# A change to a kernel

A Trainium2 kernel in raw Bass. Each change is traced through the code before it is run; then its result is given, and at the end why.

## The inputs

From the reference program:

~~~python
kernel_name = 'mk_hybrid_d1_jaxref_r8_07a818'
~~~

The reference program's inputs, by name, type and shape:

~~~text
L0_attn_a_hidden_states: float32 [4, 512, 128]
L0_attn_a_W_in: float32 [512, 128]
L0_attn_a_conv_w: float32 [256, 1, 4]
L0_attn_a_conv_b: float32 [256]
L0_attn_a_W_x: float32 [40, 256]
L0_attn_a_W_dt: float32 [256, 8]
L0_attn_a_b_dt: float32 [256]
L0_attn_a_W_out: float32 [128, 256]
L0_attn_a_A_log: float32 [256, 16]
L0_attn_a_D: float32 [256]
L0_attn_b_Wq: float32 [128, 1024]
L0_attn_b_Wkv: float32 [128, 2048]
L0_attn_b_pre_proj: float32 [16, 16]
L0_attn_b_mem_k: float32 [16, 16, 64]
L0_attn_b_mem_v: float32 [16, 16, 64]
L0_attn_b_Wout: float32 [1024, 128]
L0_attn_b_bout: float32 [128]
L0_ffn_Wqkv: float32 [6, 128, 3072]
L0_ffn_q_scale: float32 [6, 64]
L0_ffn_k_scale: float32 [6, 64]
L0_ffn_Wo: float32 [6, 1024, 128]
L0_ffn_ln_g: float32 [6, 128]
L0_ffn_ln_b: float32 [6, 128]
L0_ffn_W1: float32 [6, 128, 682]
L0_ffn_b1: float32 [6, 682]
L0_ffn_W2: float32 [6, 341, 128]
L0_ffn_b2: float32 [6, 128]
~~~

## The kernel

This version passes the check below. Parts that the changes do not touch are left out, as marked.

~~~python
from contextlib import ExitStack
import concourse.bass as bass
import numpy as np
from concourse import mybir
ALU = mybir.AluOpType
ACT = mybir.ActivationFunctionType
AX_X = mybir.AxisListType.X
F32 = mybir.dt.float32
BF16 = mybir.dt.bfloat16
U32 = mybir.dt.uint32
ds = bass.ds
P = 128
B, N, D = 4, 512, 128
H, DH = 16, 64
INNER = H * DH
WIN = 32
DEPTH = LAYERS = 6
HID = 341
PAD = WIN + 1
ROW = PAD + N
TILES = N // P
LT = B * TILES
PAIRS = H // 2
WPT = P // WIN
# ... lines 25 to 35 left out
HCH = [(0, 128), (128, 128), (256, 85)]
def rotary_tables():
    half = np.arange(0, DH, 2, dtype=np.float32)
# ... lines 39 to 44 left out
    scale = base[None, :] ** power[:, None]
    scale = np.concatenate([scale, scale], -1).astype(np.float32)
# ... lines 47 to 97 left out
def ln_scalar(act, k, s, dst, base):
    for b in range(B + 1):
# ... lines 100 to 104 left out
        if b >= 1:
# ... lines 106 to 108 left out
            act.activation(k.ln_std[:, (b - 1) % 2, :], k.psum[:, 2 + (b - 1) % 2, 0:P], ACT.Sqrt,
                           bias=k.eps[:, 0:1]).then_inc(s["ln_sd"], 1)
def ln_vector(dve, k, s, src, dst, base, gain=None, shift=None):
    for stage in range(LN_STAGES):
# ... lines 113 to 117 left out
        if 0 <= b < B:
            std = k.ln_std[:, b % 2, :]
# ... lines 120 to 128 left out
def norm_phase(k, phase):
# ... lines 130 to 132 left out
    with ExitStack() as ctx:
        s = names(ctx, phase, nc, *LN_SEMS)
        k.ln_sq = ctx.enter_context(nc.sbuf_tensor(f"{phase}_ln_sq", [P, 2, N], F32))
        k.ln_std = ctx.enter_context(nc.sbuf_tensor(f"{phase}_ln_std", [P, 2, P], F32))
# ... lines 137 to 146 left out
def load_phase(k, a):
# ... lines 148 to 150 left out
    with ExitStack() as ctx:
# ... lines 152 to 167 left out
        def _(pool):
# ... lines 169 to 181 left out
            band = k.mask_f[:, 0:2 * WIN]
            pool.wait_ge(s["built"], 1 + 7)
            pool.memset(band, 0.0).then_inc(s["built"], 1)
            for w in range(WPT):
                rows = slice(WIN * w, WIN * (w + 1))
                part = k.mask_f[rows, 0:2 * WIN]
# ... lines 188 to 262 left out
STACK = LAYERS * LT
V_DMAS = 10 * 16
EXP_LN = "natural_log_exp_and_others"
def ffn_stack(k, a, phase):
    nc = k.nc
# ... lines 268 to 274 stand in the diff
                  "ff_in", "ff_mean", "ff_centred", "ff_squared", "ff_var", "ff_x", "ff_logged", "ff_y", "ff_polish", "ff_rstd", "ff_wide", "ff_scaled",
                  "ff_gained", "gate_full", "gate_evac", "val_full", "val_evac", "out_full", "out_evac", "scrap")
        def sb(name, shape, dt=F32):
            return ctx.enter_context(nc.sbuf_tensor(f"{phase}_{name}", shape, dt))
        wqkv = sb("wqkv", [P, 3 * INNER])
        wo = sb("wo", [P, PAIRS, D])
        w1 = sb("w1", [P, 2 * HID])
        w2 = sb("w2", [P, 3, D])
        rot = sb("rot", [P, 4, TILES, DH])
# ... lines 284 to 290 stand in the diff
        qT = sb("qT", [P, PAIRS, P])
        kT = sb("kT", [P, PAIRS, 2, WIN + 2 * P])
        v_tok = sb("v_tok", [P, 2, 2, PAIRS, DH])
        v2 = sb("v2", [P, 2, WPT, 2, PAIRS, DH])
        prob = sb("prob", [P, H, 2 * WIN])
        probT = sb("probT", [P, PAIRS, P])
        top = sb("top", [P, H])
        den = sb("den", [P, H])
        rden = sb("rden", [P, H])
        o_tok = sb("o_tok", [P, H, DH])
        oT = sb("oT", [P, PAIRS, P])
        wo_sb = sb("wo_sb", [P, P])
        xn = sb("xn", [P, N])
        ffsq = sb("ffsq", [P, N])
        ffn = sb("ffn", [P, 5, P])
        std = sb("std", [P, P])
        gate = sb("gate", [P, 2, N])
        hid = sb("hid", [P, 3, N])
        psum = k.psum
        qk_bank = psum[:, 0:2, :].rearrange("p a n -> p (a n)").rearrange("p (h e) -> p h e", e=DH)
        sc_bank = psum[:, 4:6, :].rearrange("p a n -> p (a n)").rearrange("p (h w) -> p h w", w=2 * WIN)
        T0, T1, F0, F1 = 2, 3, 6, 7
        def v_sem(slot):
            return s["v_in_even"] if slot == 0 else s["v_in_odd"]
        def v_count(t, j):
            return V_DMAS * (t // 2 + 1 if isinstance(t, int) else (t - j % 2) // 2 + 1)
        def on(g, lag):
            return not isinstance(g, int) or 0 <= g - lag < STACK
        def through(g, lag):
            return min(g - lag, STACK - 1) + 1 if isinstance(g, int) else g - lag + 1
        def wait(eng, sem, count):
            if not isinstance(count, int) or count > 0:
                eng.wait_ge(s[sem], 1 + count)
        def wait_apart(eng, sem, count):
            if not isinstance(count, int) or count > 0:
# ... lines 326 to 337 stand in the diff
                def spread_v(t, slot):
                    v_in = v_sem(slot)
                    wait_apart(sp, "v0_evac", t + 1)
                    wait_apart(sp, "v1_evac", t + 1)
                    wait_apart(sp, "pv_done", t - 1)
                    for par in range(2):
                        r0 = DH * par
                        sp.dma_start(v2[r0:r0 + WIN, slot, 0, par, :, :], v_tok[P - WIN:P, 1 - slot, par, :, :]).then_inc(v_in, 16)
                        sp.dma_start(v2[r0 + WIN:r0 + 2 * WIN, slot, 0, par, :, :], v_tok[0:WIN, slot, par, :, :]).then_inc(v_in, 16)
                        for w in range(1, WPT):
                            sp.dma_start(v2[r0:r0 + 2 * WIN, slot, w, par, :, :], v_tok[WIN * (w - 1):WIN * (w + 1), slot, par, :, :]).then_inc(v_in, 16)
                def layer(L):
                    row = lambda x, c0, c1: x[L:L + 1, :, c0:c1] if isinstance(L, int) else x[ds(L, 1), :, c0:c1]
                    flat = lambda x: x.rearrange("l p n -> p (l n)")
                    wait_apart(sp, "k_full", LT * L)
                    sp.dma_start(wqkv[:, INNER:2 * INNER], flat(row(a["Wqkv"], INNER, 2 * INNER))).then_inc(s["wk_in"], 16)
                    wait_apart(sp, "v1_full", LT * L)
                    sp.dma_start(wqkv[:, 2 * INNER:3 * INNER], flat(row(a["Wqkv"], 2 * INNER, 3 * INNER))).then_inc(s["wv_in"], 16)
                    wait_apart(sp, "q_full", LT * L)
                    sp.dma_start(wqkv[:, 0:INNER], flat(row(a["Wqkv"], 0, INNER))).then_inc(s["wq_in"], 16)
                    for t in range(LT):
                        spread_v(LT * L + t, t % 2)
                        if t == 2:
                            wait_apart(sp, "wo_full", LT * L)
                            sp.dma_start(wo[:, :, :], row(a["Wo"], 0, D).rearrange("l (c p) d -> p (l c) d", p=P)).then_inc(s["wo_in"], 16)
                        if t == 6:
# ... lines 364 to 374 left out
                for sem in ("wk_in", "wv_in", "wq_in", "wo_in", "w1_in"):
# ... lines 376 to 380 left out
            def _(pe):
                def turn(bank, src, heads0, sem):
                    for c in range(4):
                        h = heads0 + 2 * c
                        last = pe.transpose(psum[:, bank, c * P:(c + 1) * P], src[:, h:h + 2, :].rearrange("p h e -> p (h e)"), k.ident[:, :])
                    last.then_inc(s[sem], 1)
                def step(L, b, j, g, ff):
                    f = None if ff is None else B * ff[0] + ff[1]
                    first = b == 0 and j == 0
                    def project(which, sem):
                        for n in range(2):
                            last = pe.matmul(psum[:, n, :], xs[:, j % 2, :], wqkv[:, INNER * which + 512 * n:INNER * which + 512 * (n + 1)], start=True, stop=True)
                        last.then_inc(s[sem], 1)
                    def free_v1():
                        wait(pe, "v1_evac", through(g, 1))
                        if f is not None:
                            wait(pe, *(("out_evac", f), ("ff_x", f + 1), ("ff_scaled", f + 1), ("val_evac", 3 * f + 3))[j])
                    def gated(c):
                        h0, m = HCH[c]
# ... lines 400 to 404 left out
                            wait(pe, "ff_gained", f + 1)
                        wait(pe, "gate_evac", n)
                        pe.matmul(psum[0:m, F0, :], w1[:, HID + h0:HID + h0 + m], xn[:, :], start=True, stop=True).then_inc(s["gate_full"], 1)
                        if c == 0:
                            wait(pe, "v1_evac", through(g, 0))
# ... lines 410 to 492 stand in the diff
                                pe.wait_ge(s["wo_in"], 1 + 16 * (L + 1))
                            wait(pe, "v0_evac", through(g, 0))
                            wait(pe, "wo_evac", through(g, 4))
                            if f is not None and j == 2:
                                wait(pe, "gate_evac", 3 * f + 3)
                            for n in range(2):
                                wait(pe, f"ot{n}_evac", through(g, 3))
# ... lines 500 to 539 stand in the diff
                groups(pe, group)
            @block.scalar
            def _(act):
                def copy(out, src):
                    return act.activation(out, src, ACT.Copy)
# ... lines 545 to 592 stand in the diff
                        sj = (j - 1) % 4
                        slot = WIN + P * (sj % 2)
                        if on(g, 2):
                            wait(act, "scores", through(g, 2))
                        for n in range(2):
                            wait(act, f"kt{n}_full", through(g, 1))
                            turned = psum[:, T0 + n, :].rearrange("p (c t) -> p c t", c=4)
                            for par in range(2):
                                rows = slice(DH * par, DH * (par + 1))
                                if sj == 1:
                                    copy(kT[rows, 4 * n:4 * n + 4, par, 0:WIN], turned[rows, :, P - WIN:P])
                                last = copy(kT[rows, 4 * n:4 * n + 4, par, slot:slot + P], turned[rows, :, :])
# ... lines 605 to 652 stand in the diff
            @block.vector
            def _(dve):
                dve.memset(kT[:, :, :, :], 0.0).then_inc(s["zeroed"], 1)
                dve.memset(v2[:, :, :, :, :, :], 0.0).then_inc(s["zeroed"], 1)
                dve.memset(v_tok[:, :, :, :, :], 0.0).then_inc(s["zeroed"], 1)
# ... lines 658 to 668 left out
                def rotate(g, j, half, name):
                    dve.wait_ge(s[f"{name}_sq"], 1 + g + 1)
                    for n in range(2):
                        wait(dve, f"{name}t{n}_full", through(g, 2))
                    cos = rot[:, half, j, :].unsqueeze(1).to_broadcast([P, H, DH])
                    dve.tensor_tensor(rope[:, j % 2, half, :, :], qk_bank, cos, ALU.mult)
                    wait(dve, f"{name}_added", through(g, 1))
# ... lines 676 to 682 stand in the diff
                    def hidden(c):
                        h0, m = HCH[c]
                        n = 3 * f + c
                        if c == 0:
                            wait(dve, "out_full", f)
                        dve.wait_ge(s["gate_evac"], 1 + n + 1)
                        dve.wait_ge(s["val_full"], 1 + n + 1)
                        dve.scalar_tensor_tensor(hid[0:m, c, :], psum[0:m, F1, :], layer_col(k.b1, ff[0], m, 0, c), gate[0:m, c % 2, :],
                                                 ALU.add, ALU.mult).then_inc(s["val_evac"], 1)
                    if on(g, 2):
                        wait(dve, "exp_done", through(g, 2))
                        dve.tensor_reduce(den[:, :], prob[:, :, :], AX_X, ALU.add).then_inc(s["summed"], 1)
                        wait(dve, "summed", through(g, 2))
                        dve.reciprocal(rden[:, :], den[:, :]).then_inc(s["rden_done"], 1)
# ... lines 697 to 709 stand in the diff
                    if f is not None and j == 1:
                        dve.wait_ge(s["ff_wide"], 1 + f + 1)
                        dve.tensor_tensor(xn[:, :], xn[:, :], psum[:, F1, :], ALU.mult).then_inc(s["ff_scaled"], 1)
# ... lines 713 to 726 stand in the diff
                        wait(dve, "top", through(g, 1))
                        for n in range(2):
                            wait(dve, f"pt{n}_full", through(g, 2))
                        dve.tensor_tensor(prob[:, :, :], sc_bank, top[:, :].unsqueeze(2).to_broadcast([P, H, 2 * WIN]), ALU.subtract).then_inc(s["sub_done"], 1)
                def group(L, b, g, ff):
                    for j in range(4):
                        step(L, b, j, g + j, ff)
                groups(dve, group)
            @block.gpsimd
            def _(pool):
                def polished(dst, x, y, z, h, sem, base, done):
                    pool.tensor_tensor(z, y, y, ALU.mult).then_inc(s[sem], 1)
                    wait(pool, sem, base + 1)
                    pool.tensor_tensor(h, z, x, ALU.mult).then_inc(s[sem], 1)
                    wait_apart(pool, sem, base + 2)
                    pool.tensor_scalar(z, h, -0.5, 1.5, ALU.mult, ALU.add).then_inc(s[sem], 1)
                    wait(pool, sem, base + 3)
                    pool.tensor_tensor(dst, y, z, ALU.mult).then_inc(s[done], 1)
                def step(L, b, j, g, ff):
                    f = None if ff is None else B * ff[0] + ff[1]
                    def add(half, name):
# ... lines 748 to 764 stand in the diff
                        wait(pool, "wo_evac", through(g, 3))
# ... lines 766 to 779 stand in the diff
                groups(pool, group)
def layer_vec(x, L):
    return x[:, L:L + 1] if isinstance(L, int) else x[:, ds(L, 1)]
def layer_col(x, L, m, which, c):
# ... lines 784 to 787 left out
def mamba_phase(k, a):
    nc = k.nc
    psum = k.psum
    with ExitStack() as ctx:
# ... lines 792 to 795 left out
        def sb(name, shape, dt=F32):
            return ctx.enter_context(nc.sbuf_tensor(f"mb_{name}", shape, dt))
# ... lines 798 to 940 left out
        with nc.Block() as block:
            @block.tensor
            def _(pe):
                with pe.Fori(0, B) as b:
                    def sums(n):
                        for c in range(CI):
# ... lines 947 to 949 left out
                            pe.matmul(psum[:, 4 + c, :], k.ident[:, :], hc[:, (CI * n + c) % 4, :], start=(n == 0), stop=(n == DS - 1),
                                      skip_group_check=True).then_inc(s["y_full"], 1)
# ... lines 952 to 1046 left out
KEYS = MEM + N
def topk_phase(k, a):
    nc = k.nc
    psum = k.psum
    with ExitStack() as ctx:
        s = names(ctx, "tk", nc, "w_in", "mem_turned", "mem_copied", "scaled", "staged", "proj_full", "proj_evac", "qs_done", "dots", "copied", "added", "m8", "removed",
                  "neg_top", "e_done", "p_done", "pt_full", "pt_evac", "pv_full", "rden", "o_done", "ot_full", "ot_evac", "y_full", "y_done", "scrap")
        def sb(name, shape, dt=F32):
            return ctx.enter_context(nc.sbuf_tensor(f"tk_{name}", shape, dt))
# ... lines 1056 to 1064 left out
        qT = sb("qT", [P, PAIRS, N])
        kT = sb("kT", [P, PAIRS, N])
# ... lines 1067 to 1069 left out
        scores = sb("scores", [P, 2, 2, KEYS])
# ... lines 1071 to 1075 left out
        rden = sb("rden", [P, 2, 1])
        o_tok = sb("o_tok", [P, H, DH])
# ... lines 1078 to 1114 left out
        QK_UNITS, V_UNITS = 4, 2
        TILE_UNITS = QK_UNITS + V_UNITS
# ... lines 1117 to 1122 left out
        def flat(x):
            return x.rearrange("p o e -> p (o e)")
# ... lines 1125 to 1188 left out
                def output(b, pos):
                    pe.wait_ge(s["o_done"], 1 + unit(b, pos + 1, 0, 0))
                    for half in range(2):
                        for c in range(4):
                            hh = 8 * half + 2 * c
                            last = pe.transpose(psum[:, 4 + half, P * c:P * (c + 1)], o_tok[:, hh:hh + 2, :].rearrange("p h e -> p (h e)"), k.ident[:, :])
                        last.then_inc(s["ot_full"], 1)
                    pe.wait_ge(s["ot_evac"], 1 + 2 * (TILES * b + pos) + 2)
                    for c in range(PAIRS):
                        last = pe.matmul(psum[:, 2, H * MEM:H * MEM + P], wout[:, c, :], oT[:, c, :], start=(c == 0), stop=(c == PAIRS - 1))
                    last.then_inc(s["y_full"], 1)
# ... lines 1200 to 1394 left out
        def sb(name, shape, dt=F32):
            return ctx.enter_context(nc.sbuf_tensor(name, shape, dt))
        k = Kit()
        k.nc = nc
        k.psum = ctx.enter_context(nc.psum_tensor("psum", [P, 8, 512], F32))
        k.X, k.XB = (sb(name, [P, B, ROW]) for name in ("X", "XB"))
        k.XA = sb("XA", [P, B + 1, ROW])
        k.ident, k.ident_bf, k.mean_w = sb("ident", [P, P]), sb("ident_bf", [P, P], BF16), sb("mean_w", [P, P])
        k.row_w = sb("row_w", [P, TILES, P])
        k.mask_f, k.causal, k.band = sb("mask_f", [P, P]), sb("causal", [P, P], BF16), sb("band", [P, 2, 8, 2 * WIN], BF16)
        k.eps, k.one, k.magic = sb("eps", [P, 1]), sb("one", [P, 1]), sb("magic", [P, 2 * H], U32)
# ... lines 1406 to 1440 left out
~~~

## The check

Each version is built for the chip and then run in the instruction-level simulator with its race detector on. The run must end, and the outputs must be finite and agree with the reference within bounds. A version can fail by a data race, a semaphore race, a deadlock, NaN or inf, wrong values, a read of memory that it has not written, or a refusal by the build. The simulator fills memory that was never written with NaN and refuses most reads of bytes that still belong to an earlier tile.

## Change 1, to the kernel above

~~~diff
--- before.py
+++ after.py
@@ -268,7 +268,7 @@
     with ExitStack() as ctx:
         s = names(ctx, phase, nc, "wk_in", "wv_in", "wq_in", "wo_in", "w1_in", "w2_in", "tabled", "zeroed",
                   "xs_ready", "k_full", "q_full", "v0_full", "v1_full", "k_sq", "q_sq", "v0_evac", "v1_evac", "v_in_even", "v_in_odd",
-                  "k_rot", "q_rot", "k_ss", "q_ss", "k_added", "q_added", "x_ready", "logged", "y_ready", "polish", "rn_ready", "k_normed", "q_normed",
+                  "k_rot", "q_rot", "k_ss", "q_ss", "k_added", "q_added", "k_clamped", "k_logged", "k_inverse", "k_polish", "k_rn", "k_normed", "q_clamped", "q_logged", "q_inverse", "q_polish", "q_rn", "q_normed",
                   "pt0_full", "pt1_full", "pt0_evac", "pt1_evac", "kt0_full", "kt1_full", "kt0_evac", "kt1_evac",
                   "qt0_full", "qt1_full", "qt0_evac", "qt1_evac", "ot0_full", "ot1_full", "ot0_evac", "ot1_evac",
                   "scores", "top", "sub_done", "exp_done", "summed", "rden_done", "pv_done", "on_done", "wo_full", "wo_evac", "res_done",
@@ -284,7 +284,7 @@
         xs = sb("xs", [P, 2, P])
         sq = sb("sq", [P, 2, H, DH])
         ss = sb("ss", [P, 2 * H])
-        nt = sb("nt", [P, 5, 2 * H])
+        nt = sb("nt", [P, 2, 5, H])
         rn = sb("rn", [P, 2 * H])
         rope = sb("rope", [P, 2, 2, H, DH])
         t2 = sb("t2", [P, 2, H, DH])
@@ -326,12 +326,16 @@
                 wait_alone(eng, s[sem], count, s["scrap"])
         def groups(eng, group):
             for b in range(B):
-                group(0, b, 4 * b, (0, b - 2) if b >= 2 else None)
+                group(0, b, 4 * b, feed_forward(0, b))
             with eng.Fori(1, LAYERS) as L:
                 for b in range(B):
-                    group(L, b, LT * L + 4 * b, (L, b - 2) if b >= 2 else (L - 1, b + 2))
+                    group(L, b, LT * L + 4 * b, feed_forward(L, b))
             for b in range(2):
-                group(LAYERS, b, STACK + 4 * b, (LAYERS - 1, b + 2))
+                group(LAYERS, b, STACK + 4 * b, feed_forward(LAYERS, b))
+        def feed_forward(L, b):
+            if b >= 2:
+                return None if isinstance(L, int) and L == LAYERS else (L, b - 2)
+            return None if isinstance(L, int) and L == 0 else (L - 1, b + 2)
         with nc.Block() as block:
             @block.sync
             def _(sp):
@@ -410,83 +414,91 @@
                             wait(pe, "ff_scaled", f + 1)
                         wait(pe, "val_evac", n)
                         pe.matmul(psum[0:m, F1, :], w1[:, h0:h0 + m], xn[:, :], start=True, stop=True).then_inc(s["val_full"], 1)
-                    if on(g, 0):
-                        if first:
-                            pe.wait_ge(s["wk_in"], 1 + 16 * (L + 1))
-                        wait(pe, "q_rot", through(g, 1))
-                        pe.wait_ge(s["xs_ready"], 1 + g + 1)
-                        project(1, "k_full")
-                    if on(g, 2):
-                        for n in range(2):
-                            if n == 0:
-                                wait(pe, "exp_done", through(g, 2))
-                            if on(g, 3):
-                                wait(pe, f"ot{n}_evac", through(g, 3))
-                            else:
-                                wait(pe, f"qt{n}_evac", through(g, 2))
-                            turn(T0 + n, prob, 8 * n, f"pt{n}_full")
-                    if on(g, 0):
-                        if first:
-                            pe.wait_ge(s["wv_in"], 1 + 16 * (L + 1))
-                        for par in range(2):
-                            if par == 0:
-                                wait(pe, "wo_evac", through(g, 4))
-                                wait(pe, "v0_evac", through(g, 1))
-                            else:
-                                free_v1()
-                            heads = wqkv[:, 2 * INNER:].rearrange("p (c r e) -> p r c e", r=2, e=DH)[:, par, :, :]
-                            pe.matmul(psum[:, F0 + par, :], xs[:, j % 2, :], heads, start=True, stop=True).then_inc(s[f"v{par}_full"], 1)
-                    if on(g, 1):
-                        wait(pe, "k_normed", through(g, 1))
-                        for n in range(2):
-                            if on(g, 2):
+                    def feed(piece):
+                        if f is None:
+                            return
+                        if piece == "mean":
+                            wait(pe, "v1_evac", through(g, 0))
+                            wait(pe, "out_evac", f)
+                            wait(pe, "ff_in", f + 1)
+                            pe.matmul(psum[:, F1, :], k.mean_w[:, :], xn[:, :], start=True, stop=True).then_inc(s["ff_mean"], 1)
+                        if piece == "var":
+                            wait(pe, "ff_squared", f + 1)
+                            for n in range(TILES):
+                                last = pe.matmul(psum[WIN * n:WIN * (n + 1), F1, 0:P], k.mean_w[:, 0:WIN], ffsq[:, P * n:P * (n + 1)], start=True, stop=True)
+                            last.then_inc(s["ff_var"], 1)
+                        if piece == "wide":
+                            wait(pe, "v1_evac", through(g, 0))
+                            wait(pe, "ff_x", f + 1)
+                            wait(pe, "ff_rstd", f + 1)
+                            for n in range(TILES):
+                                last = pe.matmul(psum[:, F1, P * n:P * (n + 1)], k.row_w[:, n, :], std[:, :], start=True, stop=True)
+                            last.then_inc(s["ff_wide"], 1)
+                        if piece == "out":
+                            pe.wait_ge(s["w2_in"], 1 + 16 * 3 * (ff[0] + 1))
+                            wait(pe, "v1_evac", through(g, 0))
+                            wait(pe, "val_evac", 3 * f + 3)
+                            for c, (h0, m) in enumerate(HCH):
+                                last = pe.matmul(psum[:, F1, :], w2[0:m, c, :], hid[0:m, c, :], start=(c == 0), stop=(c == 2))
+                            last.then_inc(s["out_full"], 1)
+                    def keys():
+                        if on(g, 0):
+                            if first:
+                                pe.wait_ge(s["wk_in"], 1 + 16 * (L + 1))
+                            wait(pe, "q_rot", through(g, 1))
+                            pe.wait_ge(s["xs_ready"], 1 + g + 1)
+                            project(1, "k_full")
+                    def values():
+                        if on(g, 0):
+                            if first:
+                                pe.wait_ge(s["wv_in"], 1 + 16 * (L + 1))
+                            for par in range(2):
+                                if par == 0:
+                                    wait(pe, "wo_evac", through(g, 4))
+                                    wait(pe, "v0_evac", through(g, 1))
+                                else:
+                                    free_v1()
+                                heads = wqkv[:, 2 * INNER:].rearrange("p (c r e) -> p r c e", r=2, e=DH)[:, par, :, :]
+                                pe.matmul(psum[:, F0 + par, :], xs[:, j % 2, :], heads, start=True, stop=True).then_inc(s[f"v{par}_full"], 1)
+                    def queries():
+                        if on(g, 0):
+                            if first:
+                                pe.wait_ge(s["wq_in"], 1 + 16 * (L + 1))
+                            wait(pe, "k_rot", g + 1)
+                            project(0, "q_full")
+                    def turn_prob():
+                        if on(g, 2):
+                            wait(pe, "exp_done", through(g, 2))
+                            for n in range(2):
+                                if on(g, 3):
+                                    wait(pe, f"ot{n}_evac", through(g, 3))
+                                else:
+                                    wait(pe, f"qt{n}_evac", through(g, 2))
+                                turn(T0 + n, prob, 8 * n, f"pt{n}_full")
+                    def turn_keys():
+                        if on(g, 1):
+                            wait(pe, "k_normed", through(g, 1))
+                            for n in range(2):
+                                if on(g, 2):
+                                    wait(pe, f"pt{n}_evac", through(g, 2))
+                                turn(T0 + n, rope[:, (j - 1) % 2, 1, :, :], 8 * n, f"kt{n}_full")
+                    def turn_queries():
+                        if on(g, 1):
+                            wait(pe, "q_normed", through(g, 1))
+                            for n in range(2):
+                                wait(pe, f"kt{n}_evac", through(g, 1))
+                                turn(T0 + n, rope[:, (j - 1) % 2, 0, :, :], 8 * n, f"qt{n}_full")
+                    def weigh():
+                        if on(g, 2):
+                            for n in range(2):
                                 wait(pe, f"pt{n}_evac", through(g, 2))
-                            turn(T0 + n, rope[:, (j - 1) % 2, 1, :, :], 8 * n, f"kt{n}_full")
-                    if f is not None and j == 2:
-                        gated(0)
-                    if on(g, 2):
-                        for n in range(2):
-                            wait(pe, f"pt{n}_evac", through(g, 2))
-                        wait(pe, "sub_done", through(g, 2))
-                        pe.wait_ge(v_sem(j % 2), 1 + v_count(g - 2, j))
-                        for c in range(PAIRS):
-                            for w in range(WPT):
-                                last = pe.matmul(psum[WIN * w:WIN * (w + 1), 4 + c // 4, (c % 4) * P:(c % 4 + 1) * P],
-                                                 probT[:, c, WIN * w:WIN * (w + 1)], v2[:, j % 2, w, :, c, :], start=True, stop=True)
-                        last.then_inc(s["pv_done"], 1)
-                    if f is not None and j == 0:
-                        wait(pe, "v1_evac", through(g, 0))
-                        wait(pe, "out_evac", f)
-                        wait(pe, "ff_in", f + 1)
-                        pe.matmul(psum[:, F1, :], k.mean_w[:, :], xn[:, :], start=True, stop=True).then_inc(s["ff_mean"], 1)
-                    if f is not None and j == 1:
-                        wait(pe, "v1_evac", through(g, 0))
-                        wait(pe, "ff_x", f + 1)
-                        wait(pe, "ff_rstd", f + 1)
-                        for n in range(TILES):
-                            last = pe.matmul(psum[:, F1, P * n:P * (n + 1)], k.row_w[:, n, :], std[:, :], start=True, stop=True)
-                        last.then_inc(s["ff_wide"], 1)
-                    if f is not None and j == 2:
-                        gated(1)
-                    if f is not None and j == 3:
-                        pe.wait_ge(s["w2_in"], 1 + 16 * 3 * (ff[0] + 1))
-                        wait(pe, "v1_evac", through(g, 0))
-                        wait(pe, "val_evac", 3 * f + 3)
-                        for c, (h0, m) in enumerate(HCH):
-                            last = pe.matmul(psum[:, F1, :], w2[0:m, c, :], hid[0:m, c, :], start=(c == 0), stop=(c == 2))
-                        last.then_inc(s["out_full"], 1)
-                    if on(g, 0):
-                        if first:
-                            pe.wait_ge(s["wq_in"], 1 + 16 * (L + 1))
-                        pe.wait_ge(s["k_rot"], 1 + g + 1)
-                        project(0, "q_full")
-                    if on(g, 1):
-                        wait(pe, "q_normed", through(g, 1))
-                        for n in range(2):
-                            wait(pe, f"kt{n}_evac", through(g, 1))
-                            turn(T0 + n, rope[:, (j - 1) % 2, 0, :, :], 8 * n, f"qt{n}_full")
-                    if f is not None and j == 2:
-                        gated(2)
+                            wait(pe, "sub_done", through(g, 2))
+                            pe.wait_ge(v_sem(j % 2), 1 + v_count(g - 2, j))
+                            for c in range(PAIRS):
+                                for w in range(WPT):
+                                    last = pe.matmul(psum[WIN * w:WIN * (w + 1), 4 + c // 4, (c % 4) * P:(c % 4 + 1) * P],
+                                                     probT[:, c, WIN * w:WIN * (w + 1)], v2[:, j % 2, w, :, c, :], start=True, stop=True)
+                            last.then_inc(s["pv_done"], 1)
                     def output():
                         if on(g, 3):
                             if b == 0 and j == 3:
@@ -500,40 +512,56 @@
                             for c in range(PAIRS):
                                 last = pe.matmul(psum[:, F0, 0:P], wo[:, c, :], oT[:, c, :], start=(c == 0), stop=(c == PAIRS - 1))
                             last.then_inc(s["wo_full"], 1)
-                    if j != 2:
-                        output()
-                    if on(g, 1):
-                        for n in range(2):
-                            wait(pe, f"kt{n}_evac", through(g, 1))
-                            wait(pe, f"qt{n}_evac", through(g, 1))
+                    def score():
+                        if on(g, 1):
+                            for n in range(2):
+                                wait(pe, f"kt{n}_evac", through(g, 1))
+                                wait(pe, f"qt{n}_evac", through(g, 1))
+                            if on(g, 2):
+                                wait(pe, "on_done", through(g, 2))
+                            sj = (j - 1) % 4
+                            for half in range(2):
+                                pe.matmul(psum[:, 4 + half, :], k.ident_bf[:, :], k.band[:, int(sj == 0), :, :].rearrange("p h w -> p (h w)"),
+                                          start=True, stop=False, skip_group_check=True)
+                            for c in range(PAIRS):
+                                for w in range(WPT):
+                                    t0 = P * (sj % 2) + WIN * w
+                                    last = pe.matmul(psum[WIN * w:WIN * (w + 1), 4 + c // 4, (c % 4) * P:(c % 4 + 1) * P],
+                                                     qT[:, c, WIN * w:WIN * (w + 1)], kT[:, c, :, t0:t0 + 2 * WIN],
+                                                     start=False, stop=True, skip_group_check=True)
+                            last.then_inc(s["scores"], 1)
+                    def turn_output():
                         if on(g, 2):
                             wait(pe, "on_done", through(g, 2))
-                        sj = (j - 1) % 4
-                        for half in range(2):
-                            pe.matmul(psum[:, 4 + half, :], k.ident_bf[:, :], k.band[:, int(sj == 0), :, :].rearrange("p h w -> p (h w)"),
-                                      start=True, stop=False, skip_group_check=True)
-                        for c in range(PAIRS):
-                            for w in range(WPT):
-                                t0 = P * (sj % 2) + WIN * w
-                                last = pe.matmul(psum[WIN * w:WIN * (w + 1), 4 + c // 4, (c % 4) * P:(c % 4 + 1) * P],
-                                                 qT[:, c, WIN * w:WIN * (w + 1)], kT[:, c, :, t0:t0 + 2 * WIN],
-                                                 start=False, stop=True, skip_group_check=True)
-                        last.then_inc(s["scores"], 1)
-                    if j == 2:
+                            for n in range(2):
+                                if on(g, 1):
+                                    wait(pe, f"qt{n}_evac", through(g, 1))
+                                else:
+                                    wait(pe, f"pt{n}_evac", through(g, 2))
+                                turn(T0 + n, o_tok, 8 * n, f"ot{n}_full")
+                    values()
+                    keys()
+                    turn_prob()
+                    if f is not None and j == 2:
+                        gated(0)
+                    else:
+                        feed({0: "mean", 1: "wide", 3: "out"}.get(j))
+                    turn_keys()
+                    weigh()
+                    if f is not None and j == 2:
+                        gated(1)
+                    turn_queries()
+                    queries()
+                    if f is not None and j == 2:
+                        gated(2)
+                        score()
                         output()
-                    if on(g, 2):
-                        wait(pe, "on_done", through(g, 2))
-                        for n in range(2):
-                            if on(g, 1):
-                                wait(pe, f"qt{n}_evac", through(g, 1))
-                            else:
-                                wait(pe, f"pt{n}_evac", through(g, 2))
-                            turn(T0 + n, o_tok, 8 * n, f"ot{n}_full")
-                    if f is not None and j == 0:
-                        wait(pe, "ff_squared", f + 1)
-                        for n in range(TILES):
-                            last = pe.matmul(psum[WIN * n:WIN * (n + 1), F1, 0:P], k.mean_w[:, 0:WIN], ffsq[:, P * n:P * (n + 1)], start=True, stop=True)
-                        last.then_inc(s["ff_var"], 1)
+                    else:
+                        output()
+                        score()
+                        if j == 0:
+                            feed("var")
+                    turn_output()
                 def group(L, b, g, ff):
                     for j in range(4):
                         step(L, b, j, g + j, ff)
@@ -545,48 +573,58 @@
                 def shifted(dst, src, b, t0, n, sem):
                     copy(dst[0:DH, :], src[0:DH, b, t0:t0 + n])
                     copy(dst[DH:P, :], src[DH:P, b, t0 - 1:t0 + n - 1]).then_inc(s[sem], 1)
-                def step(L, b, j, g, ff):
+                def step(L, b, j, g, ff, after):
                     f = None if ff is None else B * ff[0] + ff[1]
                     def flat4(x, n):
                         return x[:, 4 * n:4 * n + 4, :].rearrange("p c t -> p (c t)")
+                    def inverse(name, half, count):
+                        wait(act, f"{name}_clamped", count)
+                        act.activation(nt[:, half, 1, :], nt[:, half, 0, :], ACT.Ln).then_inc(s[f"{name}_logged"], 1)
+                        wait(act, f"{name}_logged", count)
+                        act.activation(nt[:, half, 2, :], nt[:, half, 1, :], ACT.Exp, scale=-0.5).then_inc(s[f"{name}_inverse"], 1)
                     def gelu(c):
                         h0, m = HCH[c]
                         n = 3 * f + c
                         wait(act, "val_evac", n if c == 0 else n - 1)
                         wait_apart(act, "gate_full", n + 1)
                         act.activation(gate[0:m, c % 2, :], psum[0:m, F0, :], ACT.Gelu, bias=layer_col(k.b1, ff[0], m, 1, c)).then_inc(s["gate_evac"], 1)
-                    if on(g, 2):
-                        wait(act, "sub_done", through(g, 2))
-                        act.activation(prob[:, :, :], prob[:, :, :], ACT.Exp).then_inc(s["exp_done"], 1)
-                    if f is not None and j == 0:
-                        wait(act, "val_full", 3 * f)
-                        tiles = LT * ff[0] + TILES * (ff[1] + 1)
-                        wait(act, "res_done", tiles)
-                        shifted(xn, k.XB, ff[1], PAD, N, "ff_in")
-                    if f is not None and j == 1:
-                        x, l, y = (ffn[:, n, :] for n in range(3))
-                        wait(act, "ff_rstd", f)
-                        wait(act, "ff_var", f + 1)
-                        act.activation(x, psum[:, F1, 0:P], ACT.Identity, bias=k.eps[:, 0:1]).then_inc(s["ff_x"], 1)
-                        wait(act, "ff_x", f + 1)
-                        act.activation(l, x, ACT.Ln).then_inc(s["ff_logged"], 1)
-                        wait(act, "ff_logged", f + 1)
-                        act.activation(y, l, ACT.Exp, scale=-0.5).then_inc(s["ff_y"], 1)
-                    if on(g, 0):
-                        wait(act, "k_ss", through(g, 1))
-                        wait(act, "k_full", g + 1)
-                        act.activation(sq[:, 1, :, :], qk_bank, ACT.Square).then_inc(s["k_sq"], 1)
+                    def evacuate(par):
+                        if on(g, 0):
+                            if not isinstance(g, int) or g >= 1:
+                                act.wait_ge(v_sem((j - 1) % 2), 1 + v_count(g - 1, j - 1))
+                            wait(act, f"v{par}_full", g + 1)
+                            copy(v_tok[:, j % 2, par, :, :].rearrange("p c e -> p (c e)"), psum[:, F0 + par, :]).then_inc(s[f"v{par}_evac"], 1)
+                    def square(half, name):
+                        if on(g, 0):
+                            wait(act, f"{name}_ss", through(g, 1))
+                            wait(act, f"{name}_full", g + 1)
+                            act.activation(sq[:, half, :, :], qk_bank, ACT.Square).then_inc(s[f"{name}_sq"], 1)
+                    def exponent():
+                        if on(g, 2):
+                            wait(act, "sub_done", through(g, 2))
+                            act.activation(prob[:, :, :], prob[:, :, :], ACT.Exp).then_inc(s["exp_done"], 1)
+                    def next_rows():
+                        if on(g, -1):
+                            nb = b if j < 3 else (b + 1) % B
+                            if on(g, 1):
+                                wait(act, "q_full", through(g, 1))
+                            if j == 3:
+                                wait(act, "out_evac", B * (L - 1) + nb + 1 if nb else B * L + 1)
+                            shifted(xs[:, (j + 1) % 2, :], k.XA, nb, PAD + P * ((j + 1) % 4), P, "xs_ready")
+                    if on(g, 1):
+                        inverse("q", 0, through(g, 1))
+                    evacuate(0 if j == 2 else 1)
+                    exponent()
+                    square(1, "k")
+                    if j == 2:
+                        evacuate(1)
                     if on(g, 2):
                         wait(act, "pv_done", through(g, 3))
                         for n in range(2):
                             wait(act, f"pt{n}_full", through(g, 2))
                             copy(flat4(probT, n), psum[:, T0 + n, :]).then_inc(s[f"pt{n}_evac"], 1)
-                    if on(g, 0):
-                        if not isinstance(g, int) or g >= 1:
-                            act.wait_ge(v_sem((j - 1) % 2), 1 + v_count(g - 1, j - 1))
-                        for par in range(2):
-                            wait(act, f"v{par}_full", g + 1)
-                            copy(v_tok[:, j % 2, par, :, :].rearrange("p c e -> p (c e)"), psum[:, F0 + par, :]).then_inc(s[f"v{par}_evac"], 1)
+                    if j != 2:
+                        evacuate(0)
                     if f is not None and j == 2:
                         gelu(0)
                     if on(g, 1):
@@ -605,48 +643,56 @@
                             last.then_inc(s[f"kt{n}_evac"], 1)
                     if f is not None and j == 2:
                         gelu(1)
-                    if on(g, 0):
-                        wait(act, "q_ss", through(g, 1))
-                        wait(act, "q_full", g + 1)
-                        act.activation(sq[:, 0, :, :], qk_bank, ACT.Square).then_inc(s["q_sq"], 1)
+                    if j != 2 and on(g, 0):
+                        inverse("k", 1, g + 1)
+                    if on(g, 1):
+                        for n in range(2):
+                            wait(act, f"qt{n}_full", through(g, 1))
+                            copy(flat4(qT, n), psum[:, T0 + n, :]).then_inc(s[f"qt{n}_evac"], 1)
                     if f is not None and j == 0:
                         wait(act, "ff_var", f)
                         wait(act, "ff_centred", f + 1)
                         act.activation(ffsq[:, :], xn[:, :], ACT.Square).then_inc(s["ff_squared"], 1)
-                    if on(g, 1):
-                        for n in range(2):
-                            wait(act, f"qt{n}_full", through(g, 1))
-                            copy(flat4(qT, n), psum[:, T0 + n, :]).then_inc(s[f"qt{n}_evac"], 1)
+                    if j == 2:
+                        next_rows()
+                    square(0, "q")
                     if f is not None and j == 1:
                         wait_apart(act, "ff_scaled", f + 1)
                         act.activation(xn[:, :], xn[:, :], ACT.Identity, bias=layer_vec(k.ln_b, ff[0]), scale=layer_vec(k.ln_g, ff[0])).then_inc(s["ff_gained"], 1)
                     if f is not None and j == 2:
                         gelu(2)
                         act.preload_act_table_set(EXP_LN)
-                    if on(g, -1):
-                        nb = b if j < 3 else (b + 1) % B
-                        if on(g, 1):
-                            wait(act, "q_full", through(g, 1))
-                        if j == 3:
-                            wait(act, "out_evac", B * (L - 1) + nb + 1 if nb else B * L + 1)
-                        shifted(xs[:, (j + 1) % 2, :], k.XA, nb, PAD + P * ((j + 1) % 4), P, "xs_ready")
+                    if j == 2 and on(g, 0):
+                        inverse("k", 1, g + 1)
                     if on(g, 3):
                         wait(act, "res_done", through(g, 4))
                         wait(act, "wo_full", through(g, 3))
                         copy(wo_sb[:, :], psum[:, F0, 0:P]).then_inc(s["wo_evac"], 1)
-                    if on(g, 0):
-                        wait(act, "x_ready", g + 1)
-                        act.activation(nt[:, 1, :], nt[:, 0, :], ACT.Ln).then_inc(s["logged"], 1)
-                        wait(act, "logged", g + 1)
-                        act.activation(nt[:, 2, :], nt[:, 1, :], ACT.Exp, scale=-0.5).then_inc(s["y_ready"], 1)
+                    if j != 2:
+                        next_rows()
+                    if f is not None and j == 0:
+                        x, l, y = (ffn[:, n, :] for n in range(3))
+                        wait(act, "ff_rstd", f)
+                        wait(act, "ff_var", f + 1)
+                        act.activation(x, psum[:, F1, 0:P], ACT.Identity, bias=k.eps[:, 0:1]).then_inc(s["ff_x"], 1)
+                        wait(act, "ff_x", f + 1)
+                        act.activation(l, x, ACT.Ln).then_inc(s["ff_logged"], 1)
+                        wait(act, "ff_logged", f + 1)
+                        act.activation(y, l, ACT.Exp, scale=-0.5).then_inc(s["ff_y"], 1)
+                    if j == 3 and after is not None:
+                        n = B * after[0] + after[1]
+                        wait(act, "val_full", 3 * n)
+                        wait(act, "res_done", LT * after[0] + TILES * (after[1] + 1))
+                        shifted(xn, k.XB, after[1], PAD, N, "ff_in")
                     if on(g, 2):
                         wait(act, "wo_full", through(g, 3))
                         for n in range(2):
                             wait(act, f"ot{n}_full", through(g, 2))
                             copy(flat4(oT, n), psum[:, T0 + n, :]).then_inc(s[f"ot{n}_evac"], 1)
                 def group(L, b, g, ff):
+                    after = feed_forward(L, b + 1) if b + 1 < B else feed_forward(L + 1, 0)
                     for j in range(4):
-                        step(L, b, j, g + j, ff)
+                        step(L, b, j, g + j, ff, after)
                 act.preload_act_table_set(EXP_LN)
                 shifted(xs[:, 0, :], k.XA, 0, PAD, P, "xs_ready")
                 groups(act, group)
@@ -676,7 +722,9 @@
                     sin = rot[:, 2 + half, j, :].rearrange("p (q e) -> p q e", q=2).unsqueeze(1).to_broadcast([P, H, 2, hd])
                     swapped = qk_bank.rearrange("p h (q e) -> p h q e", q=2)[:, :, ::-1, :]
                     dve.tensor_tensor(t2[:, half, :, :].rearrange("p h (q e) -> p h q e", q=2), swapped, sin, ALU.mult).then_inc(s[f"{name}_rot"], 1)
-                    wait(dve, "x_ready", through(g, 1))
+                def sum_squares(g, half, name):
+                    dve.wait_ge(s[f"{name}_sq"], 1 + g + 1)
+                    wait(dve, f"{name}_clamped", through(g, 1))
                     dve.tensor_reduce(ss[:, H * half:H * (half + 1)], sq[:, half, :, :], AX_X, ALU.add).then_inc(s[f"{name}_ss"], 1)
                 def step(L, b, j, g, ff):
                     f = None if ff is None else B * ff[0] + ff[1]
@@ -697,13 +745,8 @@
                     if on(g, 0):
                         if b == 0 and j == 0:
                             tables(L)
+                        sum_squares(g, 1, "k")
                         rotate(g, j, 1, "k")
-                    if on(g, 2):
-                        wait(dve, "rden_done", through(g, 2))
-                        for n in range(2):
-                            wait(dve, f"ot{n}_full", through(g, 3))
-                        wait(dve, "pv_done", through(g, 2))
-                        dve.tensor_tensor(o_tok[:, :, :], sc_bank, rden[:, :].unsqueeze(2).to_broadcast([P, H, DH]), ALU.mult).then_inc(s["on_done"], 1)
                     if f is not None and j == 0:
                         dve.wait_ge(s["ff_mean"], 1 + f + 1)
                         dve.tensor_tensor(xn[:, :], xn[:, :], psum[:, F1, :], ALU.subtract).then_inc(s["ff_centred"], 1)
@@ -713,14 +756,21 @@
                     if f is not None and j == 2:
                         hidden(0)
                         hidden(1)
+                    if on(g, 2):
+                        wait(dve, "rden_done", through(g, 2))
+                        for n in range(2):
+                            wait(dve, f"ot{n}_full", through(g, 3))
+                        wait(dve, "pv_done", through(g, 2))
+                        dve.tensor_tensor(o_tok[:, :, :], sc_bank, rden[:, :].unsqueeze(2).to_broadcast([P, H, DH]), ALU.mult).then_inc(s["on_done"], 1)
+                    if f is not None and j == 2:
+                        hidden(2)
                     if f is not None and j == 3:
                         dve.wait_ge(s["out_full"], 1 + f + 1)
                         dve.scalar_tensor_tensor(k.XA[:, ff[1], PAD:ROW], psum[:, F1, :], layer_vec(k.b2, ff[0]), k.XB[:, ff[1], PAD:ROW],
                                                  ALU.add, ALU.add).then_inc(s["out_evac"], 1)
                     if on(g, 0):
+                        sum_squares(g, 0, "q")
                         rotate(g, j, 0, "q")
-                    if f is not None and j == 2:
-                        hidden(2)
                     if on(g, 1):
                         wait(dve, "scores", through(g, 1))
                         dve.tensor_reduce(top[:, :], sc_bank, AX_X, ALU.max).then_inc(s["top"], 1)
@@ -748,17 +798,29 @@
                         part = rope[:, j % 2, half, :, :]
                         pool.wait_ge(s[f"{name}_rot"], 1 + g + 1)
                         pool.tensor_tensor(part, part, t2[:, half, :, :], ALU.add).then_inc(s[f"{name}_added"], 1)
-                    def norm(half, name):
-                        part = rope[:, j % 2, half, :, :]
-                        pool.wait_ge(s[f"{name}_added"], 1 + g + 1)
+                    def clamp(half, name):
+                        wait_apart(pool, f"{name}_ss", g + 1)
+                        pool.tensor_scalar(nt[:, half, 0, :], ss[:, H * half:H * (half + 1)], 1e-24, None, ALU.max).then_inc(s[f"{name}_clamped"], 1)
+                    def norm(half, name, t, slot):
+                        wait(pool, f"{name}_inverse", t + 1)
+                        part = rope[:, slot, half, :, :]
+                        polished(rn[:, H * half:H * (half + 1)], nt[:, half, 0, :], nt[:, half, 2, :], nt[:, half, 3, :], nt[:, half, 4, :],
+                                 f"{name}_polish", 3 * t, f"{name}_rn")
+                        pool.wait_ge(s[f"{name}_added"], 1 + t + 1)
+                        pool.wait_ge(s[f"{name}_rn"], 1 + t + 1)
                         pool.tensor_tensor(part, part, rn[:, H * half:H * (half + 1)].unsqueeze(2).to_broadcast([P, H, DH]),
                                            ALU.mult).then_inc(s[f"{name}_normed"], 1)
                     if f is not None and j == 1:
                         wait(pool, "ff_wide", f)
                         wait(pool, "ff_y", f + 1)
                         polished(std[:, :], ffn[:, 0, :], ffn[:, 2, :], ffn[:, 3, :], ffn[:, 4, :], "ff_polish", 3 * f, "ff_rstd")
+                    if on(g, 1):
+                        norm(0, "q", g - 1, (j - 1) % 2)
                     if on(g, 0):
+                        clamp(1, "k")
                         add(1, "k")
+                        norm(1, "k", g, j % 2)
+                        clamp(0, "q")
                     if on(g, 3):
                         jj, bb = (j - 3) % 4, (b if j == 3 else (b - 1) % B)
                         t0 = PAD + P * jj
@@ -766,14 +828,6 @@
                         pool.tensor_tensor(k.XB[:, bb, t0:t0 + P], wo_sb[:, :], k.XA[:, bb, t0:t0 + P], ALU.add).then_inc(s["res_done"], 1)
                     if on(g, 0):
                         add(0, "q")
-                        pool.wait_ge(s["k_ss"], 1 + g + 1)
-                        wait_apart(pool, "q_ss", g + 1)
-                        pool.tensor_scalar(nt[:, 0, :], ss[:, :], 1e-24, None, ALU.max).then_inc(s["x_ready"], 1)
-                        pool.wait_ge(s["y_ready"], 1 + g + 1)
-                        polished(rn[:, :], nt[:, 0, :], nt[:, 2, :], nt[:, 3, :], nt[:, 4, :], "polish", 3 * g, "rn_ready")
-                        pool.wait_ge(s["rn_ready"], 1 + g + 1)
-                        norm(1, "k")
-                        norm(0, "q")
                 def group(L, b, g, ff):
                     for j in range(4):
                         step(L, b, j, g + j, ff)
~~~

### Trace

1. Hunks in order.
 - Semaphores: `x_ready`, `logged`, `y_ready`, `polish`, `rn_ready` become one set each for k and q.
 - `nt` goes from `[P, 5, 2 * H]` to `[P, 2, 5, H]`.
 - `groups` takes its pair from a new `feed_forward`.
 - PE: the body is split into functions and reordered to `values()`, `keys()`, `turn_prob()`, and so on. It touches banks 0 to 7, `xs`, `rope`, `prob`, `o_tok`.
 - - ACT: `inverse` per half, `evacuate` split, `next_rows` moved, the `ff_in` copy moved to j == 3 of the previous group, the `ff_x` chain moved to j == 0.
 - DVE: `sum_squares` precedes `rotate`; `on_done` and `hidden(2)` move.
 - Pool: `clamp` and `norm` per half, with the q norm one step late.

2. Sizes. `nt` keeps 2*5*16 = 160 floats per partition, so SBUF use does not grow. `nt[:, half, n, :]` is [P, H], matching `ss[:, H * half:...]` and `rn[:, H * half:...]`. The shapes agree.

3. `feed_forward` against the old expressions. (0, b≥2) gives (0, b-2); (0, b<2) gives None. For loop register L, b≥2 gives (L, b-2) and b<2 gives (L-1, b+2). For LAYERS, b<2 gives (5, b+2). All equal the old pairs. ACT's `after` at L=6, b=1 is `feed_forward(6, 2)` = None, so no copy past the end.

4. PE, first trip, g=0, j=0, L=0, f=None. The calls begin `values()` and then `keys()`. In `values()`, `on(0, 0)` and `first` hold, so `pe.wait_ge(s["wv_in"], 1 + 16 * (L + 1))` waits for 17. For par 0, `through(0, 4)` = -3 and `through(0, 1)` = 0, so neither wait is issued. Then `pe.matmul(psum[:, F0 + par, :], xs[:, j % 2, :], heads, ...)` reads xs slot 0. For par 1, `free_v1()` issues nothing, since `through(0, 1)` = 0 and f is None.

5. Who writes xs slot 0, and does PE know it is done? The writer is ACT at the start of the same block: `shifted(xs[:, 0, :], k.XA, 0, PAD, P, "xs_ready")`. Its signal is awaited by PE in one printed place, `pe.wait_ge(s["xs_ready"], 1 + g + 1)`, inside `keys()`. Before the change that wait came ahead of the V matmul, since the K projection was first. Now `keys()` follows `values()`.

6. Could `wv_in` carry the order? The DMA is issued by sync after `wait_apart(sp, "v1_full", LT * L)` with count 0, which waits on nothing, and it writes only `wqkv`. Nothing in that chain follows ACT's copy. PE reaches `groups(pe, group)` directly after its definitions, and no wait stands before step 0. The big picture page of the Trainium skill says engines run in parallel and synchronize only through semaphores, so the read at g=0 is unordered with the write, even if the weight DMA happens to make PE late.

7. Next trip, g=1, j=1. `values()` waits `v0_evac` for 1 and `v1_evac` for 1, both raised by ACT in step 0. ACT's step 0 order is `evacuate(1)`, `square(1, "k")`, `evacuate(0)`, `inverse("k", ...)`, `square(0, "q")`, and only then `next_rows()`, which writes xs slot 1. Neither evacuation covers that write. PE's last work in step 0 is `queries()`, and `square(0, "q")` must first see `q_full`, so PE can reach the V matmul of g=1 before slot 1 has been written at all. This would be a read of slot 1 before it is written, a consequence of the same missing order.

8. Middle trip, g=18 (L=1, b=0, j=2). The waits are `wo_evac` for tile 14, `v0_evac` and `v1_evac` for tile 17, and `val_evac`/`ff_scaled` where f exists; here f is set and j=2 waits `ff_scaled`. In step 17 (j=1) ACT raises `wo_evac` and both evacuations before `next_rows()`. The `ff_scaled` signal is DVE's, after `ff_wide`, which follows `ff_x` made by ACT in step 16. The `next_rows()` of step 17 is not covered there either.

9. Does the reverse hazard hold, a later xs write over this read? `next_rows` waits `q_full` through(g, 1), and `queries()` follows `values()` on PE; matmuls complete in program order by the TensorE page, so the overwrite is safe. Only the read side is open.

10. Could an earlier deadlock hide it? At g=0 ACT's `evacuate(1)` needs `v1_full`, which PE supplies without a wait. `square(1, "k")` needs `k_full`, which needs `xs_ready`, already given. DVE `sum_squares` needs `k_sq`; Pool `clamp` needs `k_ss`; ACT `inverse("k", 1, 1)` needs `k_clamped`. PE `queries()` needs `k_rot`, from DVE after `k_sq`. Step 0 closes no cycle.

11. Remaining moves. The `ff_in` copy at j == 3 of b=1 needs `res_done` = LT*L+4. Tile 3's residual is in Pool's step 6, before step 7, so it closes. The `ff_x` chain at j == 0 waits `ff_var`; PE's `feed("var")` waits `ff_squared`, which ACT issues earlier in that step. The late q norm at g uses slot (j-1)%2 and `wait(pool, "q_inverse", t + 1)`, with t = g-1; ACT runs `inverse("q", 0, through(g, 1))` at the head of step g. These close.

12. Weighing. The V projection's read of `xs` comes ahead of the only wait on `xs_ready`. It is unordered at g=0 on every schedule, and that is met before the possible unwritten read at g=1. The forecast is that the race detector reports ACT's write of `xs` against PE's matmul read; a report as an unwritten read or NaN is the lesser possibility.

Verdict before the run: it fails with a data race (chance of passing: 3 in 100).

### Result

The version failed with a data race.

~~~text
RaceCondition: Single-core race (core 0)
READ(f0_xs) without proper synchronization with prior op WRITE(f0_xs) which is Activation instruction #240, but this READ is only synchronized with Activation instructions through #239.
Prior Instruction I-8077 : ACT Activation out=[dt.float32@f0_xs_set:[[256, 64], [1, 128]]] in=[dt.float32@XA_set+33:[[2725, 64], [1, 128]], 0, 1, 0] func=ActivationFunctionType.Copy 
Current Instruction I-2970 :  PE Matmult wait:S[f0_wv_in]>=17 out=[dt.float32@psum_set+3072:[[4096, 128], [1, 512]]] in=[dt.float32@f0_wqkv_set+2048:[[3072, 128], [128, 8], [1, 64]], dt.float32@f0_xs_set:[[256, 128], [1, 128]]] start_tensor_calc=True stop_tensor_calc=True tile_size=(128, 128) tile_position=(0, 0)  update:S[f0_v0_full]++1
~~~

## Trying a fix

Step 5 found it. Activation #240 is the `XA` to `f0_xs` copy; I-2970 is PE's first V matmul, waiting only for `f0_wv_in` 17. The `xs_ready` wait must move from `keys()` into `values()`, now the first reader in every step.

~~~diff
--- before.py
+++ after.py
@@ -447,5 +447,4 @@
                                 pe.wait_ge(s["wk_in"], 1 + 16 * (L + 1))
                             wait(pe, "q_rot", through(g, 1))
-                            pe.wait_ge(s["xs_ready"], 1 + g + 1)
                             project(1, "k_full")
                     def values():
@@ -453,4 +452,5 @@
                             if first:
                                 pe.wait_ge(s["wv_in"], 1 + 16 * (L + 1))
+                            pe.wait_ge(s["xs_ready"], 1 + g + 1)
                             for par in range(2):
                                 if par == 0:
~~~

Every V matmul now follows ACT's copy, and PE order covers the K and Q projections. ACT's `next_rows()` in step g-1 needs nothing from PE's step g, so no cycle appears. The next `xs_ready` increment follows `v0_full` or `q_full` of step g, hence the wait. The main risk is a second fault among the many other moves, where several left-out lines cannot be checked. Chance of passing: 82 in 100.

The patched version passed the check.

The pass confirms that the wait on `xs_ready` was the missing order, and no second fault appeared among the other moves; the patched version was not run on a chip. The patch cures the fault, adds no order beyond need and gives up no part of the change: `values()` still precedes `keys()`. Three moves, such as the split norm, the late q norm and the earlier `ff_in` copy, passed only together, so none is proven alone.

## Why change 1 failed

The deciding rule comes from the code and the big picture page of the Trainium skill: engines synchronize only through semaphores, so the first reader on a queue needs a wait ahead of it that can pass only after the write, on the writer's own semaphore or on one raised after it. In the kernel before the change, `project(1, "k_full")` stood first in each step behind that wait, and PE queue order covered the later V matmul. A chip has the same missing order and could read old `xs`. The wait on the weight load may hide it at g=0, but the steps that are not first in a layer wait on no `wv_in` load (not run).

The trace in hindsight. Steps 4 to 6 decided it, and the message confirms writer and reader. Step 10 is false in "which PE supplies without a wait": PE first waits `wv_in` for 17, as step 4 says. That DMA is issued at count 0, so the finding of no cycle in step 0 stands. The second hazard, slot 1 at g=1 in step 7, and the middle trip of step 8 recount correctly: `v0_evac` and `v1_evac` of step 0 both precede `next_rows()`. No run shows them. The patched version lacks them, since the moved wait applies at every g that has a V projection.

To carry over. When a reordering on one engine's queue puts a different reader of a shared buffer first, check that a wait which can pass only after the write to that buffer stands ahead of the new first reader.
